# A change to a kernel

A Trainium2 kernel in Tile for eight cores. Each change is traced through the code before it is run; then its result is given, and at the end why.

## The inputs

From the reference program:

~~~python
kernel_name = 'mk_adaln_d1_jaxref_r4_26d60f'
~~~

The reference program's inputs, by name, type and shape, before any split over the cores:

~~~text
L0_attn_X: bfloat16 [2, 1024, 512]
L0_attn_W_in: bfloat16 [512, 1536]
L0_attn_b_in: bfloat16 [1536]
L0_attn_W_out: bfloat16 [512, 512]
L0_attn_b_out: bfloat16 [512]
L0_attn_gamma: bfloat16 [512]
L0_attn_beta: bfloat16 [512]
L0_ffn_gate_w: bfloat16 [512, 8]
L0_ffn_w_gate: bfloat16 [8, 512, 352]
L0_ffn_w_up: bfloat16 [8, 512, 352]
L0_ffn_w_down: bfloat16 [8, 352, 512]
L0_ffn_sw_gate: bfloat16 [512, 704]
L0_ffn_sw_up: bfloat16 [512, 704]
L0_ffn_sw_down: bfloat16 [704, 512]
L0_c: bfloat16 [2, 512]
L0_wmod: bfloat16 [512, 3072]
~~~

## The kernel

This version passes the check below.

~~~python
import numpy as np
import ml_dtypes
import concourse.bass as bass
from concourse import mybir
AF = mybir.ActivationFunctionType
ALU = mybir.AluOpType
F32 = mybir.dt.float32
BF = mybir.dt.bfloat16
U32 = mybir.dt.uint32
GROUPS = [list(range(8))]
def input_shard_spec():
    return {
        "L0_attn_X": ("core_a", ("core_b", "hbm"), None),
        "L0_c": ("core_a", None),
    }
def _core_table():
    tab = np.zeros((8, 128, 544), np.float32)
    inv = 1.0 / 10000.0 ** (np.arange(0, 256, 2, dtype=np.float32) / np.float32(256))
    for r in range(8):
        for t in range(2):
            pos = (r % 4) * 256 + t * 128 + np.arange(128, dtype=np.float32)
            ang = (pos[:, None] * inv[None, :]).astype(np.float32)
            tab[r, :, t * 128 : (t + 1) * 128] = np.cos(ang)
            tab[r, :, 256 + t * 128 : 256 + (t + 1) * 128] = np.sin(ang)
        b = r // 4
        tab[r, :, 512 + 16 * b : 512 + 16 * b + 16] = 1.0
    return tab.astype(ml_dtypes.bfloat16)
def _shared_table():
    tab = np.zeros((128, 512), np.float32)
    tab[:, 0:128] = np.eye(128)
    tab[:, 128:256] = np.triu(np.ones((128, 128)), 1)
    tab[:, 256:384] = 1.0
    tab[:, 384:512] = np.arange(128)[None, :]
    return tab.astype(ml_dtypes.bfloat16)
def kernel(tc, ins, outs):
    nc = tc.nc
    X, Win, b_in = ins["L0_attn_X"], ins["L0_attn_W_in"], ins["L0_attn_b_in"]
    Wout, b_out = ins["L0_attn_W_out"], ins["L0_attn_b_out"]
    gamma, beta = ins["L0_attn_gamma"], ins["L0_attn_beta"]
    c_in, wmod = ins["L0_c"], ins["L0_wmod"]
    out = outs[0]
    core_tab = nc.inline_tensor(_core_table(), name="core_tab")
    sh_tab = nc.inline_tensor(_shared_table(), name="sh_tab")
    def sync_after(later, earlier):
        tc.add_manual_dep(
            later.ins, earlier.ins.name,
            mybir.DependencyInfo(mybir.DependencyClass.Sync, mybir.DependencyReason.DATA),
            reason="loads behind the exchange",
        )
    with (
        tc.sbuf_pool(name="w", bufs=1) as wp,
        tc.psum_pool(name="ps", bufs=4) as pp,
        tc.psum_pool(name="kv", bufs=4) as kvp,
    ):
        def bank(dt=F32):
            return pp.tile([128, 512 if dt == F32 else 1024], dt, tag="ps", name="ps")
        def kbank():
            return kvp.tile([128, 512], F32, tag="kv", name="kv")
        engs = {mybir.EngineType.PE, mybir.EngineType.Activation, mybir.EngineType.DVE, mybir.EngineType.Pool, mybir.EngineType.SP}
        with tc.sbuf_pool(name="a", bufs=1) as ap, tc.sbuf_pool(name="r", bufs=2) as rp, tc.manual_schedule(engines=engs):
            x = ap.tile([128, 2, 512], BF, name="x")
            xv = X[0].rearrange("(t p) d -> p t d", p=128)
            cT = ap.tile([128, 4], BF, name="cT")
            nc.scalar.dma_start(out=cT[:], in_=c_in[0, :].rearrange("(p j) -> p j", j=4))
            for t in range(2):
                nc.sync.dma_start(out=x[:, t, :], in_=xv[:, t, :])
            sht = wp.tile([128, 512], BF, name="sht")
            nc.scalar.dma_start(out=sht[:], in_=sh_tab[:, :])
            wms = [ap.tile([128, 4, n], BF, name=f"wm{i}") for i, n in enumerate((1024, 512, 1024, 512))]
            wmo = (0, 1024, 1536, 2560)
            def wmcol(i):
                g = (0, 0, 1, 2, 2, 3)[i]
                return wms[g], i * 512 - wmo[g]
            wmv = wmod[:, :].rearrange("(p j) n -> p j n", j=4)
            for j in range(2):
                nc.sync.dma_start(out=wms[0][:, 2 * j : 2 * j + 2, :], in_=wmv[:, 2 * j : 2 * j + 2, 0:1024])
            winq = ap.tile([128, 4, 512], BF, name="winq")
            win = [ap.tile([128, 1024], BF, name=f"win{k}") for k in range(4)]
            winv = Win[:, :].rearrange("(k p) n -> p k n", p=128)
            nc.sync.dma_start(out=win[0][:], in_=winv[:, 0, 512:1536])
            nc.sync.dma_start(out=wms[1][:], in_=wmv[:, :, 1024:1536])
            for k in range(1, 4):
                nc.sync.dma_start(out=win[k][:], in_=winv[:, k, 512:1536])
            pid = nc.sync.partition_id()
            tab = ap.tile([128, 544], BF, name="tab")
            nc.sync.dma_start(out=tab[:], in_=core_tab[bass.ds(pid, 1), :, :].rearrange("o p n -> p (o n)"))
            nc.sync.dma_start(out=winq[:], in_=winv[:, :, 0:512])
            wout = ap.tile([128, 4, 512], BF, name="wout")
            nc.sync.dma_start(out=wout[:, 0:2, :], in_=Wout[0:256, :].rearrange("(p k) n -> p k n", k=2))
            nc.sync.dma_start(out=wout[:, 2:4, :], in_=Wout[256:512, :].rearrange("(k p) n -> p k n", p=128))
            nc.sync.dma_start(out=wms[2][:], in_=wmv[:, :, 1536:2560])
            late = []
            swg = wp.tile([128, 4, 1408], BF, name="swg")
            nc.sync.dma_start(out=swg[:, :, 0:704], in_=ins["L0_ffn_sw_gate"][:, :].rearrange("(k p) n -> p k n", p=128))
            heat = ap.tile([128, 512], BF, name="heat")
            nc.vector.memset(heat[:], 0.0)
            warm = ap.tile([1, 2], F32, name="warm")
            nc.vector.memset(warm[:], 0.0)
            nc.scalar.activation(warm[:, 1:2], warm[:, 0:1], AF.Silu)
            nhalf = ap.tile([128, 2], F32, name="nhalf")
            nc.vector.memset(nhalf[:], -0.5)
            gbt = ap.tile([128, 4, 33], BF, name="gbt")
            nc.vector.memset(gbt[:], 0.0)
            inv512 = ap.tile([128, 1], BF, name="inv512")
            nc.vector.memset(inv512[:], 1.0 / 512)
            ms = ap.tile([128, 2, 33], BF, name="ms")
            nc.vector.memset(ms[:], 0.0)
            one4 = ap.tile([1, 132], BF, name="one4")
            nc.vector.memset(one4[:], 1.0)
            hot33 = ap.tile([1, 33], BF, name="hot33")
            nc.vector.memset(hot33[:], 0.0)
            nc.vector.memset(hot33[:, 32:33], 1.0)
            ef = ap.tile([128, 8], F32, name="ef")
            nc.vector.memset(ef[:], float(np.e))
            def heater(n):
                hot = bank()
                for _ in range(n):
                    nc.tensor.matmul(hot[:], heat[:, 0:128], heat[:], start=True, stop=True)
            heater(10)
            gbr = ap.tile([8, 128], BF, name="gbr")
            nc.gpsimd.dma_start(out=gbr[0:4, :], in_=gamma[:].rearrange("(k p) -> k p", p=128))
            nc.gpsimd.dma_start(out=gbr[4:8, :], in_=beta[:].rearrange("(k p) -> k p", p=128))
            brow = ap.tile([1, 1536], BF, name="brow")
            nc.gpsimd.dma_start(out=brow[:], in_=b_in[:].rearrange("(o n) -> o n", o=1))
            bor = ap.tile([1, 512], BF, name="bor")
            nc.gpsimd.dma_start(out=bor[:], in_=b_out[:].rearrange("(o n) -> o n", o=1))
            gw = ap.tile([128, 4, 8], BF, name="gw")
            nc.gpsimd.dma_start(out=gw[:], in_=ins["L0_ffn_gate_w"][:, :].rearrange("(k p) e -> p k e", p=128))
            cos = tab[:, 0:256].rearrange("p (t n) -> p t n", t=2)
            sin = tab[:, 256:512].rearrange("p (t n) -> p t n", t=2)
            amask = tab[:, 512:544].rearrange("p (s c) -> p s c", s=8)
            idb = sht[:, 0:128]
            onesb = sht[:, 256:384]
            cs = ap.tile([128, 4], BF, name="cs")
            nc.scalar.activation(cs[:], cT[:], AF.Silu)
            csr = ap.tile([128, 4, 128], BF, name="csr")
            nc.scalar.copy(csr[:], cs[:].rearrange("p (j o) -> p j o", o=1).broadcast_to([128, 4, 128]))
            def bcast(ps, i, js):
                w, o = wmcol(i)
                for j in js:
                    nc.tensor.matmul(ps[:], csr[:, j, :], w[:, j, o : o + 512], start=j == 0, stop=j == 3)
                return ps
            def cols(ps, off, i, js, first, last):
                w, o = wmcol(i)
                for j in js:
                    for q in range(4):
                        nc.tensor.matmul(ps[:, off + q : off + q + 1], w[:, j, o + q * 128 : o + q * 128 + 128], cs[:, j : j + 1], start=first and j == 0 and q == 0, stop=last and j == 3 and q == 3)
            def plus_one(ps, off):
                nc.tensor.matmul(ps[:, off : off + 4], one4[:, 0:128], one4[:, 128:132], start=False, stop=False)
            def rstd(mv, name):
                v = ap.tile([128, 2], F32, name=name + "v")
                r = ap.tile([128, 2], F32, name=name + "r")
                nc.vector.tensor_scalar(v[:], mv[:, :, 1], 1e-5, None, op0=ALU.add)
                nc.gpsimd.tensor_tensor(r[:], v[:], nhalf[:], op=ALU.pow)
                return r
            def stats(src, name):
                mv = ap.tile([128, 2, 2], F32, name=name + "mv")
                st = rp.tile([128, 2, 6], F32, name="st")
                for t in range(2):
                    nc.vector.bn_stats(st[:, t, :], src[:, t, :])
                for t in range(2):
                    nc.vector.bn_aggr(mv[:, t, :], st[:, t, :])
                return mv, rstd(mv, name)
            mv1, r1 = stats(x, "s1")
            pgb = bank(BF)
            nc.tensor.transpose(pgb[:, 0:8], gbr[:], idb[0:8, 0:8])
            pcol = bank()
            cols(pcol, 4, 1, (0, 1), True, False)
            cols(pcol, 0, 0, (0, 1), False, False)
            plus_one(pcol, 4)
            pca, psa = kbank(), kbank()
            bcast(pca, 1, (0, 1))
            bcast(psa, 0, (0, 1))
            g32 = ap.tile([128, 8], F32, name="g32")
            nc.vector.tensor_copy(g32[:], pgb[:, 0:8])
            nc.gpsimd.tensor_scalar(gbt[:, :, 0], g32[:, 0:4], -1.0, None, op0=ALU.mult)
            nc.gpsimd.tensor_copy(gbt[:, :, 32], g32[:, 4:8])
            z = ap.tile([128, 2, 512], BF, name="z", tag="t2a")
            for t in range(2):
                nc.vector.tensor_scalar(z[:, t, :], x[:, t, :], mv1[:, t, 0:1], r1[:, t : t + 1], op0=ALU.subtract, op1=ALU.mult)
            pz = []
            for kk in range(2):
                p = bank(BF)
                for t in range(2):
                    for k2 in range(2):
                        k = kk * 2 + k2
                        nc.tensor.transpose(p[:, k2 * 256 + t * 128 : k2 * 256 + t * 128 + 128], z[:, t, k * 128 : k * 128 + 128], idb)
                pz.append(p)
            cols(pcol, 4, 1, (2, 3), False, False)
            cols(pcol, 0, 0, (2, 3), False, True)
            mc = ap.tile([128, 4, 4], F32, name="mc")
            pc2 = pcol[:, 0:8].rearrange("p (a k) -> p a k", a=2)
            nc.vector.tensor_tensor(mc[:, 2:4, :], pc2, g32[:, 0:4].rearrange("p (o k) -> p o k", o=1).broadcast_to([128, 2, 4]), op=ALU.mult)
            nc.vector.tensor_copy(mc[:, 0:2, :], pc2)
            bcast(pca, 1, (2, 3))
            bcast(psa, 0, (2,))
            nc.tensor.matmul(psa[:], one4[:, 0:128], bor[:], start=False, stop=False)
            bcast(psa, 0, (3,))
            hg = ap.tile([128, 4, 256], BF, name="hg", tag="t2d")
            hT = ap.tile([128, 4, 256], BF, name="hT", tag="t2c")
            ca1 = ap.tile([128, 512], F32, name="ca1")
            sab = ap.tile([128, 512], F32, name="sab")
            def hmake(dst, a, b, k):
                src = pz[k // 2][:, (k % 2) * 256 : (k % 2) * 256 + 256]
                if k < 2:
                    nc.scalar.activation(dst[:, k, :], src, AF.Identity, bias=mc[:, b, k : k + 1], scale=mc[:, a, k : k + 1])
                else:
                    nc.vector.tensor_scalar(dst[:, k, :], src, mc[:, a, k : k + 1], mc[:, b, k : k + 1], op0=ALU.mult, op1=ALU.add)
            for k in range(4):
                hmake(hg, 3, 2, k)
            for k in range(4):
                hmake(hT, 1, 0, k)
            nc.scalar.activation(ca1[:], pca[:], AF.Identity, bias=1.0)
            hsq = ap.tile([128, 4, 256], BF, name="hsq", tag="t2b")
            for k in (1, 0):
                nc.vector.tensor_tensor(hsq[:, 2 * k : 2 * k + 2, :], hT[:, 2 * k : 2 * k + 2, :], hT[:, 2 * k : 2 * k + 2, :], op=ALU.mult)
            nc.vector.tensor_copy(sab[:], psa[:])
            hb = ap.tile([128, 2, 512], F32, name="hb", tag="t4a")
            def hbmake(t):
                nc.gpsimd.tensor_scalar(hb[:, t, :], x[:, t, :], mv1[:, t, 0:1], r1[:, t : t + 1], op0=ALU.subtract, op1=ALU.mult)
                nc.gpsimd.tensor_tensor(hb[:, t, :], hb[:, t, :], ca1[:], op=ALU.mult)
                nc.gpsimd.tensor_tensor(hb[:, t, :], hb[:, t, :], sab[:], op=ALU.add)
            hbmake(0)
            kv = [[kbank() for _ in range(2)] for _ in range(2)]
            sb = [bank(), bank()]
            for i in range(2):
                nc.tensor.matmul(sb[i][0:33, :], hot33[:], brow[:, 512 + i * 512 : 1024 + i * 512], start=True, stop=False)
            def split(ap2, i):
                return (
                    ap2[:, 512 * i : 512 * i + 256].rearrange("p (n e) -> p e n", e=2),
                    ap2[:, 512 * i + 256 : 512 * i + 512],
                )
            def sbrow(i, k):
                nc.tensor.matmul(sb[i][0:33, :], gbt[:, k, :], win[k][:, i * 512 : i * 512 + 512], start=False, stop=k == 3)
            def kvmm(k):
                for t in range(2):
                    for i in range(2):
                        for h, rhs in enumerate(split(win[k][:], i)):
                            nc.tensor.matmul(kv[t][i][:, h * 256 : h * 256 + 256], hg[:, k, t * 128 : t * 128 + 128], rhs, start=k == 0 and h == 0, stop=False)
            sbrow(0, 0)
            sbrow(1, 0)
            kvmm(0)
            pga = bank()
            cols(pga, 0, 2, (0, 1, 2, 3), True, True)
            gcol = ap.tile([128, 3, 4], F32, name="gcol")
            nc.vector.tensor_scalar(gcol[:, 0, :], pga[:, 0:4], 0.0, -0.5, op0=ALU.is_ge, op1=ALU.add)
            nc.scalar.activation(gcol[:, 1, :], pga[:, 0:4], AF.Abs, scale=2.0)
            nc.vector.scalar_tensor_tensor(gcol[:, 2, :], gcol[:, 1, :], 0.5, gcol[:, 0, :], op0=ALU.max, op1=ALU.mult)
            ghl = ap.tile([128, 2, 4], BF, name="ghl")
            nc.vector.tensor_copy(ghl[:, 0, :], gcol[:, 2, :])
            nc.vector.tensor_tensor(ghl[:, 1, :], gcol[:, 2, :], ghl[:, 0, :], op=ALU.subtract)
            gd = ap.tile([128, 2, 4, 128], BF, name="gd")
            for a in range(2):
                nc.vector.tensor_tensor(
                    gd[:, a, :, :],
                    ghl[:, a, :].rearrange("p (k o) -> p k o", o=1).broadcast_to([128, 4, 128]),
                    idb.rearrange("p (o n) -> p o n", o=1).broadcast_to([128, 4, 128]),
                    op=ALU.mult,
                )
            sbrow(0, 1)
            sbrow(1, 1)
            kvmm(1)
            psS = bank()
            for t in range(2):
                for m, src in ((0, hT), (1, hsq)):
                    for k2 in range(4):
                        nc.tensor.matmul(psS[:, 2 * m + t : 2 * m + t + 1], src[:, k2, t * 128 : t * 128 + 128], inv512[:], start=k2 == 0, stop=k2 == 3)
            pgr = bank()
            for a in range(2):
                nc.tensor.matmul(pgr[:], onesb, gd[:, a, :, :].rearrange("p k n -> p (k n)"), start=a == 0, stop=a == 1)
            s4 = ap.tile([128, 2, 2], F32, name="s4")
            nc.vector.tensor_copy(s4[:], psS[:, 0:4].rearrange("p (m t) -> p m t", m=2))
            msq = ap.tile([128, 2], F32, name="msq")
            nc.vector.tensor_tensor(msq[:], s4[:, 0, :], s4[:, 0, :], op=ALU.mult)
            var = ap.tile([128, 2], F32, name="var")
            nc.vector.scalar_tensor_tensor(var[:], s4[:, 1, :], 1e-5, msq[:], op0=ALU.add, op1=ALU.subtract)
            r2 = ap.tile([128, 2], F32, name="r2")
            nc.gpsimd.tensor_tensor(r2[:], var[:], nhalf[:], op=ALU.pow)
            nc.vector.tensor_copy(ms[:, :, 0], s4[:, 0, :])
            ga = ap.tile([128, 512], F32, name="ga")
            nc.scalar.copy(ga[:], pgr[:])
            gah = ap.tile([128, 512], BF, name="gah")
            nc.scalar.copy(gah[:], pgr[:])
            sbrow(0, 2)
            sbrow(1, 2)
            kvmm(2)
            sbrow(0, 3)
            sbrow(1, 3)
            kvmm(3)
            nc.vector.tensor_tensor(ms[:, :, 32], var[:], r2[:], op=ALU.mult)
            base = ap.tile([128, 2, 512], F32, name="base")
            def basemake(t):
                nc.vector.tensor_tensor(base[:, t, :], hb[:, t, :], ga[:], op=ALU.mult)
                nc.vector.tensor_tensor(base[:, t, :], base[:, t, :], x[:, t, :], op=ALU.add)
            basemake(0)
            hbmake(1)
            psM = bank()
            for t in range(2):
                nc.tensor.matmul(psM[0:33, t * 128 : t * 128 + 128], ms[:, t, :], idb, start=True, stop=True)
            sbr = ap.tile([33, 1536], BF, name="sbr")
            nc.scalar.copy(sbr[:, 512:1024], sb[0][0:33, :])
            mrows = ap.tile([33, 256], BF, name="mrows")
            nc.scalar.copy(mrows[:], psM[0:33, 0:256])
            nc.vector.tensor_copy(sbr[:, 1024:1536], sb[1][0:33, :])
            for t in range(2):
                for i in (1, 0):
                    for h, rhs in enumerate(split(sbr[:, :], 1 + i)):
                        nc.tensor.matmul(kv[t][i][:, h * 256 : h * 256 + 256], mrows[:, t * 128 : t * 128 + 128], rhs, start=False, stop=h == 1)
            sbq = bank()
            nc.tensor.matmul(sbq[0:33, :], hot33[:], brow[:, 0:512], start=True, stop=False)
            for k in range(4):
                nc.tensor.matmul(sbq[0:33, :], gbt[:, k, :], winq[:, k, :], start=False, stop=k == 3)
            qT = ap.tile([128, 4, 256], BF, name="qT")
            qsl = [slice(0, 256, 2), slice(1, 256, 2), slice(256, 384), slice(384, 512)]
            pqs = [bank(), bank()]
            for c in range(4):
                for k in range(4):
                    nc.tensor.matmul(pqs[c // 2][:, (c % 2) * 256 : (c % 2) * 256 + 256], winq[:, k, qsl[c]], hg[:, k, :], start=k == 0 and c % 2 == 0, stop=False)
            nrm = ap.tile([128, 2, 2], F32, name="nrm")
            Ps, P1s, ws = [], [], []
            for t in range(2):
                ks = ap.tile([128, 2, 512], BF, name=f"ks{t}")
                nc.scalar.copy(ks[:, 1, :], kv[t][1][:])
                nc.vector.tensor_copy(ks[:, 0, :], kv[t][0][:])
                for i in (1, 0):
                    junk = rp.tile([128, 512], BF, name="junk")
                    nc.scalar.activation(junk[:], ks[:, i, :], AF.Square, scale=2.0 if i == 0 else 1.0, accum_out=nrm[:, t, i : i + 1])
                U = rp.tile([128, 2, 128], BF, name="U")
                W = rp.tile([128, 2, 128], BF, name="W")
                P = ap.tile([128, 512], BF, name=f"P{t}")
                P1 = ap.tile([128, 128], BF, name=f"P1{t}")
                cb2 = cos[:, t : t + 1, :].broadcast_to([128, 2, 128])
                sb2 = sin[:, t : t + 1, :].broadcast_to([128, 2, 128])
                nc.vector.tensor_tensor(U[:], ks[:, :, 0:128], cb2, op=ALU.mult)
                nc.vector.tensor_tensor(W[:], ks[:, :, 128:256], sb2, op=ALU.mult)
                nc.vector.tensor_tensor(P[:], ks[:, 0, :], ks[:, 1, :], op=ALU.mult)
                nc.vector.tensor_tensor(U[:], U[:], W[:], op=ALU.subtract)
                nc.vector.tensor_tensor(P1[:], U[:, 0, :], U[:, 1, :], op=ALU.mult)
                pr = rp.tile([128, 1], F32, name="pr")
                nc.gpsimd.tensor_tensor(pr[:], nrm[:, t, 0:1], nrm[:, t, 1:2], op=ALU.mult)
                w = ap.tile([128, 2], BF, name=f"w{t}")
                nc.gpsimd.tensor_tensor(w[:, 0:1], pr[:], nhalf[:, 0:1], op=ALU.pow)
                nc.gpsimd.tensor_scalar(w[:, 1:2], w[:, 0:1], -1.0, None, op0=ALU.mult)
                Ps.append(P)
                P1s.append(P1)
                ws.append(w)
            nc.scalar.copy(sbr[:, 0:512], sbq[0:33, :])
            psA = bank()
            for c in range(4):
                terms = []
                for t in range(2):
                    P, P1, w = Ps[t], P1s[t], ws[t]
                    if c == 0:
                        terms += [(P1[:], w[:, 0:1])]
                    elif c == 1:
                        terms += [(P[:, 0:128], w[:, 0:1]), (P[:, 128:256], w[:, 0:1]), (P1[:], w[:, 1:2])]
                    else:
                        terms += [(P[:, c * 128 : c * 128 + 128], w[:, 0:1])]
                for i, (l, r) in enumerate(terms):
                    nc.tensor.matmul(psA[:, c : c + 1], l, r, start=i == 0, stop=i == len(terms) - 1)
            for c in range(4):
                nc.tensor.matmul(pqs[c // 2][:, (c % 2) * 256 : (c % 2) * 256 + 256], sbr[:, qsl[c]], mrows[:], start=False, stop=c % 2 == 1)
            amine = ap.tile([128, 4], F32, name="amine")
            woutg = ap.tile([128, 4, 512], BF, name="woutg")
            def woutmake(c):
                nc.vector.tensor_tensor(woutg[:, c, :], wout[:, c, :], gah[:], op=ALU.mult)
            basemake(1)
            woutmake(0)
            acopy = nc.vector.tensor_scalar(amine[:], psA[:, 0:4], 0.125, None, op0=ALU.add)
            aall = ap.tile([128, 8, 4], F32, name="aall")
            with tc.collective(replica_groups=GROUPS, shared_outs=[aall[:]], sems=1) as cc:
                (recv,) = cc.sems
                inc = cc.remote_dma_broadcast_einops(aall[:], amine[:], remote_sem=recv, repeat="R p f -> S p R f")
                cc.wait_inc(recv, inc, acquire=[aall[:]])
            for i in range(2):
                nc.scalar.copy(qT[:, i * 2 : i * 2 + 2, :], pqs[i][:].rearrange("p (a n) -> p a n", a=2))
            late.append(nc.sync.dma_start(out=swg[:, :, 704:1408], in_=ins["L0_ffn_sw_up"][:, :].rearrange("(k p) n -> p k n", p=128)))
            sync_after(late[0], acopy)
            swd = wp.tile([128, 6, 512], BF, name="swd")
            nc.gpsimd.memset(swd[0:64, 5, :], 0.0)
            nc.sync.dma_start(out=swd[:, 0:5, :], in_=ins["L0_ffn_sw_down"][0:640, :].rearrange("(k p) n -> p k n", p=128))
            nc.sync.dma_start(out=swd[64:128, 5, :], in_=ins["L0_ffn_sw_down"][640:704, :])
            wgu, wdn = [], []
            for e in range(8):
                g = wp.tile([128, 4, 704], BF, name=f"wgu{e}")
                d = wp.tile([128, 3, 512], BF, name=f"wdn{e}")
                nc.gpsimd.memset(d[0:32, 2, :], 0.0)
                nc.sync.dma_start(out=g[:, :, 0:352], in_=ins["L0_ffn_w_gate"][e].rearrange("(k p) n -> p k n", p=128))
                nc.sync.dma_start(out=g[:, :, 352:704], in_=ins["L0_ffn_w_up"][e].rearrange("(k p) n -> p k n", p=128))
                nc.sync.dma_start(out=d[:, 0:2, :], in_=ins["L0_ffn_w_down"][e, 0:256, :].rearrange("(k p) n -> p k n", p=128))
                nc.sync.dma_start(out=d[32:128, 2, :], in_=ins["L0_ffn_w_down"][e, 256:352, :])
                wgu.append(g)
                wdn.append(d)
                if e == 0:
                    nc.sync.dma_start(out=wms[3][:], in_=wmv[:, :, 2560:3072])
            pcol2 = bank()
            cols(pcol2, 4, 4, (0, 1, 2, 3), True, False)
            plus_one(pcol2, 4)
            cols(pcol2, 0, 3, (0, 1, 2, 3), False, True)
            mc2 = ap.tile([128, 2, 4], F32, name="mc2")
            nc.scalar.copy(mc2[:], pcol2[:, 0:8].rearrange("p (a k) -> p a k", a=2))
            gw32 = ap.tile([128, 4, 8], F32, name="gw32")
            nc.gpsimd.tensor_tensor(gw32[:], gw[:], mc2[:, 1, :].rearrange("p (k o) -> p k o", o=1).broadcast_to([128, 4, 8]), op=ALU.mult)
            gwhl = ap.tile([128, 4, 16], BF, name="gwhl")
            nc.gpsimd.tensor_copy(gwhl[:, :, 0:8], gw32[:])
            nc.gpsimd.tensor_tensor(gwhl[:, :, 8:16], gw32[:], gwhl[:, :, 0:8], op=ALU.subtract)
            sbb = ap.tile([128, 4, 128], BF, name="sbb")
            nc.gpsimd.tensor_copy(sbb[:], mc2[:, 0, :].rearrange("p (k o) -> p k o", o=1).broadcast_to([128, 4, 128]))
            heater(6)
            for c in range(1, 4):
                woutmake(c)
            am = ap.tile([128, 8, 4], F32, name="am")
            nc.vector.tensor_tensor(am[:], aall[:], amask, op=ALU.mult)
            A = ap.tile([128, 4], F32, name="A")
            nc.vector.tensor_reduce(A[:], am[:].rearrange("p s c -> p c s"), axis=mybir.AxisListType.X, op=ALU.add)
            qa = ap.tile([128, 4, 256], BF, name="qa")
            for c in range(4):
                if c == 2:
                    nc.scalar.activation(qa[:, c, :], qT[:, c, :], AF.Copy, scale=A[:, c : c + 1])
                else:
                    nc.vector.tensor_scalar(qa[:, c, :], qT[:, c, :], A[:, c : c + 1], None, op0=ALU.mult)
            x2 = wp.tile([128, 2, 512], F32, name="x2")
            mv3 = ap.tile([128, 2, 2], F32, name="mv3")
            st3 = ap.tile([128, 2, 6], F32, name="st3")
            pys = []
            for t in range(2):
                py = bank()
                for c in range(4):
                    nc.tensor.matmul(py[:], qa[:, c, t * 128 : t * 128 + 128], woutg[:, c, :], start=c == 0, stop=c == 3)
                pys.append(py)
            for t in range(2):
                nc.vector.scalar_tensor_tensor(x2[:, t, :], pys[t][:], r2[:, t : t + 1], base[:, t, :], op0=ALU.mult, op1=ALU.add)
                nc.vector.bn_stats(st3[:, t, :], x2[:, t, :])
            for t in range(2):
                nc.vector.bn_aggr(mv3[:, t, :], st3[:, t, :])
            heater(12)
            r3 = rstd(mv3, "s3")
            nmr = ap.tile([128, 2], F32, name="nmr")
            nc.vector.scalar_tensor_tensor(nmr[:], mv3[:, :, 0], -1.0, r3[:], op0=ALU.mult, op1=ALU.mult)
            z32 = ap.tile([128, 2, 512], F32, name="z32", tag="t4a")
            zh = ap.tile([128, 2, 512], BF, name="zh", tag="t2a")
            zl = ap.tile([128, 2, 512], BF, name="zl", tag="t2b")
            for t in range(2):
                nc.vector.tensor_scalar(zh[:, t, :], x2[:, t, :], mv3[:, t, 0:1], r3[:, t : t + 1], op0=ALU.subtract, op1=ALU.mult)
                nc.scalar.activation(z32[:, t, :], x2[:, t, :], AF.Identity, bias=nmr[:, t : t + 1], scale=r3[:, t : t + 1])
            zhT = ap.tile([128, 4, 256], BF, name="zhT", tag="t2c")
            zlT = ap.tile([128, 4, 256], BF, name="zlT", tag="t2d")
            h2T = wp.tile([128, 4, 256], BF, name="h2T")
            def transp(src):
                ps2 = [bank(BF), bank(BF)]
                for t in range(2):
                    for k in range(4):
                        o = (k % 2) * 256 + t * 128
                        nc.tensor.transpose(ps2[k // 2][:, o : o + 128], src[:, t, k * 128 : k * 128 + 128], idb)
                return ps2
            pzh = transp(zh)
            for k in range(4):
                src = pzh[k // 2][:, (k % 2) * 256 : (k % 2) * 256 + 256]
                if k < 2:
                    nc.scalar.activation(h2T[:, k, :], src, AF.Identity, bias=mc2[:, 0, k : k + 1], scale=mc2[:, 1, k : k + 1])
                else:
                    nc.vector.tensor_scalar(h2T[:, k, :], src, mc2[:, 1, k : k + 1], mc2[:, 0, k : k + 1], op0=ALU.mult, op1=ALU.add)
            nc.scalar.copy(zhT[:, 0:2, :], pzh[0][:, 0:512].rearrange("p (k n) -> p k n", k=2))
            nc.vector.tensor_copy(zhT[:, 2:4, :], pzh[1][:, 0:512].rearrange("p (k n) -> p k n", k=2))
            for t in range(2):
                nc.vector.tensor_tensor(zl[:, t, :], z32[:, t, :], zh[:, t, :], op=ALU.subtract)
            pzl = transp(zl)
            nc.scalar.copy(zlT[:, 0:2, :], pzl[0][:, 0:512].rearrange("p (k n) -> p k n", k=2))
            nc.vector.tensor_copy(zlT[:, 2:4, :], pzl[1][:, 0:512].rearrange("p (k n) -> p k n", k=2))
            iota8 = sht[:, 384:392]
            comb = wp.tile([128, 2, 8], F32, name="comb")
            for t in range(2):
                pl = bank()
                for k in range(4):
                    nc.tensor.matmul(pl[:, 0:8], sbb[:, k, :], gw[:, k, :], start=k == 0, stop=False)
                for k in range(4):
                    nc.tensor.matmul(pl[:, 0:8], zhT[:, k, t * 128 : t * 128 + 128], gwhl[:, k, 0:8], start=False, stop=False)
                    nc.tensor.matmul(pl[:, 0:8], zhT[:, k, t * 128 : t * 128 + 128], gwhl[:, k, 8:16], start=False, stop=False)
                    nc.tensor.matmul(pl[:, 0:8], zlT[:, k, t * 128 : t * 128 + 128], gwhl[:, k, 0:8], start=False, stop=k == 3)
                lg = rp.tile([128, 8], F32, name="lg")
                nc.vector.tensor_copy(lg[:], pl[:, 0:8])
                mx = rp.tile([128, 8], F32, name="mx")
                nc.vector.max(mx[:], lg[:])
                ix = rp.tile([128, 8], U32, name="ix")
                nc.vector.max_index(ix[:], mx[:], lg[:])
                ixf = rp.tile([128, 2], F32, name="ixf")
                nc.vector.tensor_copy(ixf[:], ix[:, 0:2])
                dl = rp.tile([128, 8], F32, name="dl")
                nc.vector.tensor_scalar(dl[:], mx[:], mx[:, 0:1], None, op0=ALU.subtract)
                ex = rp.tile([128, 8], F32, name="ex")
                nc.gpsimd.tensor_tensor(ex[:], ef[:], dl[:], op=ALU.pow)
                sm = rp.tile([128, 1], F32, name="sm")
                nc.vector.tensor_reduce(sm[:], ex[:], axis=mybir.AxisListType.X, op=ALU.add)
                rs = rp.tile([128, 1], F32, name="rs")
                nc.vector.reciprocal(rs[:], sm[:])
                tw = rp.tile([128, 2], F32, name="tw")
                nc.vector.tensor_scalar(tw[:], ex[:, 0:2], rs[:], None, op0=ALU.mult)
                o1 = rp.tile([128, 8], F32, name="o1")
                o2 = rp.tile([128, 8], F32, name="o2")
                nc.vector.tensor_scalar(o1[:], iota8, ixf[:, 0:1], tw[:, 0:1], op0=ALU.is_equal, op1=ALU.mult)
                nc.vector.tensor_scalar(o2[:], iota8, ixf[:, 1:2], tw[:, 1:2], op0=ALU.is_equal, op1=ALU.mult)
                nc.vector.tensor_tensor(comb[:, t, :], o1[:], o2[:], op=ALU.add)
            pgv = bcast(bank(), 5, range(4))
            gs = rp.tile([128, 512], F32, name="gs", tag="tmp")
            gm = rp.tile([128, 512], F32, name="gm", tag="tmp")
            gbv = wp.tile([128, 512], F32, name="gbv")
            nc.vector.tensor_scalar(gs[:], pgv[:], 0.0, -0.5, op0=ALU.is_ge, op1=ALU.add)
            nc.scalar.activation(gm[:], pgv[:], AF.Abs, scale=2.0)
            nc.vector.scalar_tensor_tensor(gbv[:], gm[:], 0.5, gs[:], op0=ALU.max, op1=ALU.mult)
        with tc.sbuf_pool(name="m", bufs=1) as ap, tc.sbuf_pool(name="mr", bufs=2) as rp:
            acc = ap.tile([128, 2, 512], F32, name="acc")
            def ffn(wg, goff, uoff, starts, wd, first, e):
                gt = rp.tile([128, 6, 256], BF, name="gt")
                for i, s in enumerate(starts):
                    pg = bank()
                    for k in range(4):
                        nc.tensor.matmul(pg[:, 0:256], wg[:, k, goff + s : goff + s + 128], h2T[:, k, :], start=k == 0, stop=k == 3)
                    for k in range(4):
                        nc.tensor.matmul(pg[:, 256:512], wg[:, k, uoff + s : uoff + s + 128], h2T[:, k, :], start=k == 0, stop=k == 3)
                    sg = rp.tile([128, 256], BF, name="sg")
                    nc.scalar.activation(sg[:], pg[:, 0:256], AF.Silu)
                    nc.vector.tensor_tensor(gt[:, i, :], sg[:], pg[:, 256:512], op=ALU.mult)
                n = len(starts)
                for t in range(2):
                    po = kbank()[:]
                    for i in range(n):
                        nc.tensor.matmul(po, gt[:, i, t * 128 : t * 128 + 128], wd[:, i, :], start=i == 0, stop=i == n - 1)
                    if first:
                        nc.scalar.copy(acc[:, t, :], po)
                    else:
                        nc.vector.scalar_tensor_tensor(acc[:, t, :], po, comb[:, t, e : e + 1], acc[:, t, :], op0=ALU.mult, op1=ALU.add)
            ffn(swg, 0, 704, [0, 128, 256, 384, 512, 576], swd, True, 0)
            for e in range(8):
                ffn(wgu[e], 0, 352, [0, 128, 224], wdn[e], False, e)
            fin = ap.tile([128, 2, 512], BF, name="fin")
            for t in range(2):
                tmp = rp.tile([128, 512], F32, name="tmp")
                nc.vector.tensor_tensor(tmp[:], acc[:, t, :], gbv[:], op=ALU.mult)
                nc.vector.tensor_tensor(fin[:, t, :], tmp[:], x2[:, t, :], op=ALU.add)
            gath = ap.tile([128, 8, 1024], BF, name="gath")
            with tc.collective(replica_groups=GROUPS, shared_outs=[gath[:]], sems=1) as cc:
                (recv,) = cc.sems
                inc = cc.remote_dma_broadcast_einops(gath[:], fin[:].rearrange("p t d -> p (t d)"), remote_sem=recv, repeat="R p f -> S p R f")
                cc.wait_inc(recv, inc, acquire=[gath[:]])
            nc.sync.dma_start(
                out=out[:, :, :].rearrange("b s d -> (b s) d").rearrange("(r t p) d -> p r t d", r=8, t=2),
                in_=gath[:].rearrange("p r (t d) -> p r t d", t=2),
            )
~~~

## The check

Each version is built for the chip and then run in the instruction-level simulator with its race detector on. The run must end, and the outputs must be finite and agree with the reference within bounds. A version can fail by a data race, a semaphore race, a deadlock, NaN or inf, wrong values, a read of memory that it has not written, or a refusal by the build. The simulator fills memory that was never written with NaN and refuses most reads of bytes that still belong to an earlier tile. Tile gives a tile its slot at its first write; tiles of one tag take their slots in the order in which the code first writes them, while other ready work may be reordered; a deadlock over slots is found when the kernel is built. The race detector takes semaphore waits and drains, with what follows from them, as order. Queue order serves between TensorE's matmuls and transposes, except in the row-tile case below; on another engine it does not order a compute instruction's write after an earlier compute instruction's read, whatever the distance. It also counts as data races, when nothing orders them, two engines on one PSUM bank and 32-partition quadrant, reads included; two matmuls from different row tiles of one tiling mode into one bank and quadrant; and two Pool instructions in which different Q7 cores both read or both write the same 16 partitions, the cores being counted from each operand's start partition. A wait on an engine's compute instruction covers its earlier compute instructions. Most reads of SBUF or PSUM bytes last written under another tensor's name are refused, padding included.

## Change 1, to the kernel above

~~~diff
--- before.py
+++ after.py
@@ -92,6 +92,10 @@
             late = []
             swg = wp.tile([128, 4, 1408], BF, name="swg")
             nc.sync.dma_start(out=swg[:, :, 0:704], in_=ins["L0_ffn_sw_gate"][:, :].rearrange("(k p) n -> p k n", p=128))
+            nc.sync.dma_start(out=swg[:, :, 704:1408], in_=ins["L0_ffn_sw_up"][:, :].rearrange("(k p) n -> p k n", p=128))
+            swd = wp.tile([128, 6, 512], BF, name="swd")
+            nc.sync.dma_start(out=swd[:, 0:5, :], in_=ins["L0_ffn_sw_down"][0:640, :].rearrange("(k p) n -> p k n", p=128))
+            nc.sync.dma_start(out=swd[64:128, 5, :], in_=ins["L0_ffn_sw_down"][640:704, :])
             heat = ap.tile([128, 512], BF, name="heat")
             nc.vector.memset(heat[:], 0.0)
             warm = ap.tile([1, 2], F32, name="warm")
@@ -175,6 +179,9 @@
             nc.vector.tensor_copy(g32[:], pgb[:, 0:8])
             nc.gpsimd.tensor_scalar(gbt[:, :, 0], g32[:, 0:4], -1.0, None, op0=ALU.mult)
             nc.gpsimd.tensor_copy(gbt[:, :, 32], g32[:, 4:8])
+            sb = [bank(), bank()]
+            for i in range(2):
+                nc.tensor.matmul(sb[i][0:33, :], hot33[:], brow[:, 512 + i * 512 : 1024 + i * 512], start=True, stop=False)
             z = ap.tile([128, 2, 512], BF, name="z", tag="t2a")
             for t in range(2):
                 nc.vector.tensor_scalar(z[:, t, :], x[:, t, :], mv1[:, t, 0:1], r1[:, t : t + 1], op0=ALU.subtract, op1=ALU.mult)
@@ -221,10 +228,8 @@
                 nc.gpsimd.tensor_tensor(hb[:, t, :], hb[:, t, :], ca1[:], op=ALU.mult)
                 nc.gpsimd.tensor_tensor(hb[:, t, :], hb[:, t, :], sab[:], op=ALU.add)
             hbmake(0)
+            hbmake(1)
             kv = [[kbank() for _ in range(2)] for _ in range(2)]
-            sb = [bank(), bank()]
-            for i in range(2):
-                nc.tensor.matmul(sb[i][0:33, :], hot33[:], brow[:, 512 + i * 512 : 1024 + i * 512], start=True, stop=False)
             def split(ap2, i):
                 return (
                     ap2[:, 512 * i : 512 * i + 256].rearrange("p (n e) -> p e n", e=2),
@@ -240,23 +245,6 @@
             sbrow(0, 0)
             sbrow(1, 0)
             kvmm(0)
-            pga = bank()
-            cols(pga, 0, 2, (0, 1, 2, 3), True, True)
-            gcol = ap.tile([128, 3, 4], F32, name="gcol")
-            nc.vector.tensor_scalar(gcol[:, 0, :], pga[:, 0:4], 0.0, -0.5, op0=ALU.is_ge, op1=ALU.add)
-            nc.scalar.activation(gcol[:, 1, :], pga[:, 0:4], AF.Abs, scale=2.0)
-            nc.vector.scalar_tensor_tensor(gcol[:, 2, :], gcol[:, 1, :], 0.5, gcol[:, 0, :], op0=ALU.max, op1=ALU.mult)
-            ghl = ap.tile([128, 2, 4], BF, name="ghl")
-            nc.vector.tensor_copy(ghl[:, 0, :], gcol[:, 2, :])
-            nc.vector.tensor_tensor(ghl[:, 1, :], gcol[:, 2, :], ghl[:, 0, :], op=ALU.subtract)
-            gd = ap.tile([128, 2, 4, 128], BF, name="gd")
-            for a in range(2):
-                nc.vector.tensor_tensor(
-                    gd[:, a, :, :],
-                    ghl[:, a, :].rearrange("p (k o) -> p k o", o=1).broadcast_to([128, 4, 128]),
-                    idb.rearrange("p (o n) -> p o n", o=1).broadcast_to([128, 4, 128]),
-                    op=ALU.mult,
-                )
             sbrow(0, 1)
             sbrow(1, 1)
             kvmm(1)
@@ -265,9 +253,6 @@
                 for m, src in ((0, hT), (1, hsq)):
                     for k2 in range(4):
                         nc.tensor.matmul(psS[:, 2 * m + t : 2 * m + t + 1], src[:, k2, t * 128 : t * 128 + 128], inv512[:], start=k2 == 0, stop=k2 == 3)
-            pgr = bank()
-            for a in range(2):
-                nc.tensor.matmul(pgr[:], onesb, gd[:, a, :, :].rearrange("p k n -> p (k n)"), start=a == 0, stop=a == 1)
             s4 = ap.tile([128, 2, 2], F32, name="s4")
             nc.vector.tensor_copy(s4[:], psS[:, 0:4].rearrange("p (m t) -> p m t", m=2))
             msq = ap.tile([128, 2], F32, name="msq")
@@ -277,35 +262,31 @@
             r2 = ap.tile([128, 2], F32, name="r2")
             nc.gpsimd.tensor_tensor(r2[:], var[:], nhalf[:], op=ALU.pow)
             nc.vector.tensor_copy(ms[:, :, 0], s4[:, 0, :])
-            ga = ap.tile([128, 512], F32, name="ga")
-            nc.scalar.copy(ga[:], pgr[:])
-            gah = ap.tile([128, 512], BF, name="gah")
-            nc.scalar.copy(gah[:], pgr[:])
             sbrow(0, 2)
             sbrow(1, 2)
             kvmm(2)
+            nc.vector.tensor_tensor(ms[:, :, 32], var[:], r2[:], op=ALU.mult)
             sbrow(0, 3)
             sbrow(1, 3)
+            psM = bank()
+            for t in range(2):
+                nc.tensor.matmul(psM[0:33, t * 128 : t * 128 + 128], ms[:, t, :], idb, start=True, stop=True)
+            mrows = ap.tile([33, 256], BF, name="mrows")
+            nc.scalar.copy(mrows[:], psM[0:33, 0:256])
             kvmm(3)
-            nc.vector.tensor_tensor(ms[:, :, 32], var[:], r2[:], op=ALU.mult)
+            sbr = ap.tile([33, 1536], BF, name="sbr")
+            nc.scalar.copy(sbr[:, 512:1024], sb[0][0:33, :])
+            nc.vector.tensor_copy(sbr[:, 1024:1536], sb[1][0:33, :])
+            for t in range(2):
+                for i in (1, 0):
+                    for h, rhs in enumerate(split(sbr[:, :], 1 + i)):
+                        nc.tensor.matmul(kv[t][i][:, h * 256 : h * 256 + 256], mrows[:, t * 128 : t * 128 + 128], rhs, start=False, stop=h == 1)
             base = ap.tile([128, 2, 512], F32, name="base")
             def basemake(t):
                 nc.vector.tensor_tensor(base[:, t, :], hb[:, t, :], ga[:], op=ALU.mult)
                 nc.vector.tensor_tensor(base[:, t, :], base[:, t, :], x[:, t, :], op=ALU.add)
-            basemake(0)
-            hbmake(1)
-            psM = bank()
-            for t in range(2):
-                nc.tensor.matmul(psM[0:33, t * 128 : t * 128 + 128], ms[:, t, :], idb, start=True, stop=True)
-            sbr = ap.tile([33, 1536], BF, name="sbr")
-            nc.scalar.copy(sbr[:, 512:1024], sb[0][0:33, :])
-            mrows = ap.tile([33, 256], BF, name="mrows")
-            nc.scalar.copy(mrows[:], psM[0:33, 0:256])
-            nc.vector.tensor_copy(sbr[:, 1024:1536], sb[1][0:33, :])
-            for t in range(2):
-                for i in (1, 0):
-                    for h, rhs in enumerate(split(sbr[:, :], 1 + i)):
-                        nc.tensor.matmul(kv[t][i][:, h * 256 : h * 256 + 256], mrows[:, t * 128 : t * 128 + 128], rhs, start=False, stop=h == 1)
+            pga = bank()
+            cols(pga, 0, 2, (0, 1, 2, 3), True, True)
             sbq = bank()
             nc.tensor.matmul(sbq[0:33, :], hot33[:], brow[:, 0:512], start=True, stop=False)
             for k in range(4):
@@ -316,6 +297,7 @@
             for c in range(4):
                 for k in range(4):
                     nc.tensor.matmul(pqs[c // 2][:, (c % 2) * 256 : (c % 2) * 256 + 256], winq[:, k, qsl[c]], hg[:, k, :], start=k == 0 and c % 2 == 0, stop=False)
+            psA = bank()
             nrm = ap.tile([128, 2, 2], F32, name="nrm")
             Ps, P1s, ws = [], [], []
             for t in range(2):
@@ -341,51 +323,60 @@
                 w = ap.tile([128, 2], BF, name=f"w{t}")
                 nc.gpsimd.tensor_tensor(w[:, 0:1], pr[:], nhalf[:, 0:1], op=ALU.pow)
                 nc.gpsimd.tensor_scalar(w[:, 1:2], w[:, 0:1], -1.0, None, op0=ALU.mult)
-                Ps.append(P)
-                P1s.append(P1)
-                ws.append(w)
-            nc.scalar.copy(sbr[:, 0:512], sbq[0:33, :])
-            psA = bank()
-            for c in range(4):
-                terms = []
-                for t in range(2):
-                    P, P1, w = Ps[t], P1s[t], ws[t]
-                    if c == 0:
-                        terms += [(P1[:], w[:, 0:1])]
-                    elif c == 1:
-                        terms += [(P[:, 0:128], w[:, 0:1]), (P[:, 128:256], w[:, 0:1]), (P1[:], w[:, 1:2])]
-                    else:
-                        terms += [(P[:, c * 128 : c * 128 + 128], w[:, 0:1])]
-                for i, (l, r) in enumerate(terms):
-                    nc.tensor.matmul(psA[:, c : c + 1], l, r, start=i == 0, stop=i == len(terms) - 1)
+                acc_terms = [
+                    (0, P1[:], w[:, 0:1]), (1, P[:, 0:128], w[:, 0:1]), (1, P[:, 128:256], w[:, 0:1]),
+                    (2, P[:, 256:384], w[:, 0:1]), (3, P[:, 384:512], w[:, 0:1]), (1, P1[:], w[:, 1:2]),
+                ]
+                for i, (c, l, r) in enumerate(acc_terms):
+                    nc.tensor.matmul(psA[:, c : c + 1], l, r, start=t == 0 and i == 0, stop=t == 1 and i == 5)
+                if t == 0:
+                    nc.scalar.copy(sbr[:, 0:512], sbq[0:33, :])
+                    gcol = ap.tile([128, 3, 4], F32, name="gcol")
+                    nc.vector.tensor_scalar(gcol[:, 0, :], pga[:, 0:4], 0.0, -0.5, op0=ALU.is_ge, op1=ALU.add)
+                    nc.scalar.activation(gcol[:, 1, :], pga[:, 0:4], AF.Abs, scale=2.0)
+                    nc.vector.scalar_tensor_tensor(gcol[:, 2, :], gcol[:, 1, :], 0.5, gcol[:, 0, :], op0=ALU.max, op1=ALU.mult)
+                    ghl = ap.tile([128, 2, 4], BF, name="ghl")
+                    nc.vector.tensor_copy(ghl[:, 0, :], gcol[:, 2, :])
+                    nc.vector.tensor_tensor(ghl[:, 1, :], gcol[:, 2, :], ghl[:, 0, :], op=ALU.subtract)
+                    gd = ap.tile([128, 2, 4, 128], BF, name="gd")
+                    for a in range(2):
+                        nc.gpsimd.tensor_tensor(
+                            gd[:, a, :, :],
+                            ghl[:, a, :].rearrange("p (k o) -> p k o", o=1).broadcast_to([128, 4, 128]),
+                            idb.rearrange("p (o n) -> p o n", o=1).broadcast_to([128, 4, 128]),
+                            op=ALU.mult,
+                        )
+            pgr = bank()
+            for a in range(2):
+                nc.tensor.matmul(pgr[:], onesb, gd[:, a, :, :].rearrange("p k n -> p (k n)"), start=a == 0, stop=a == 1)
             for c in range(4):
                 nc.tensor.matmul(pqs[c // 2][:, (c % 2) * 256 : (c % 2) * 256 + 256], sbr[:, qsl[c]], mrows[:], start=False, stop=c % 2 == 1)
             amine = ap.tile([128, 4], F32, name="amine")
-            woutg = ap.tile([128, 4, 512], BF, name="woutg")
-            def woutmake(c):
-                nc.vector.tensor_tensor(woutg[:, c, :], wout[:, c, :], gah[:], op=ALU.mult)
-            basemake(1)
-            woutmake(0)
             acopy = nc.vector.tensor_scalar(amine[:], psA[:, 0:4], 0.125, None, op0=ALU.add)
             aall = ap.tile([128, 8, 4], F32, name="aall")
             with tc.collective(replica_groups=GROUPS, shared_outs=[aall[:]], sems=1) as cc:
                 (recv,) = cc.sems
                 inc = cc.remote_dma_broadcast_einops(aall[:], amine[:], remote_sem=recv, repeat="R p f -> S p R f")
                 cc.wait_inc(recv, inc, acquire=[aall[:]])
+            ga = ap.tile([128, 512], F32, name="ga")
+            nc.scalar.copy(ga[:], pgr[:])
+            gah = ap.tile([128, 512], BF, name="gah")
+            nc.scalar.copy(gah[:], pgr[:])
+            woutg = ap.tile([128, 4, 512], BF, name="woutg")
+            def woutmake(c):
+                nc.vector.tensor_tensor(woutg[:, c, :], wout[:, c, :], gah[:], op=ALU.mult)
             for i in range(2):
                 nc.scalar.copy(qT[:, i * 2 : i * 2 + 2, :], pqs[i][:].rearrange("p (a n) -> p a n", a=2))
-            late.append(nc.sync.dma_start(out=swg[:, :, 704:1408], in_=ins["L0_ffn_sw_up"][:, :].rearrange("(k p) n -> p k n", p=128)))
-            sync_after(late[0], acopy)
-            swd = wp.tile([128, 6, 512], BF, name="swd")
-            nc.gpsimd.memset(swd[0:64, 5, :], 0.0)
-            nc.sync.dma_start(out=swd[:, 0:5, :], in_=ins["L0_ffn_sw_down"][0:640, :].rearrange("(k p) n -> p k n", p=128))
-            nc.sync.dma_start(out=swd[64:128, 5, :], in_=ins["L0_ffn_sw_down"][640:704, :])
             wgu, wdn = [], []
             for e in range(8):
                 g = wp.tile([128, 4, 704], BF, name=f"wgu{e}")
                 d = wp.tile([128, 3, 512], BF, name=f"wdn{e}")
                 nc.gpsimd.memset(d[0:32, 2, :], 0.0)
-                nc.sync.dma_start(out=g[:, :, 0:352], in_=ins["L0_ffn_w_gate"][e].rearrange("(k p) n -> p k n", p=128))
+                if e == 0:
+                    nc.gpsimd.memset(swd[0:64, 5, :], 0.0)
+                late.append(nc.sync.dma_start(out=g[:, :, 0:352], in_=ins["L0_ffn_w_gate"][e].rearrange("(k p) n -> p k n", p=128)))
+                if e == 0:
+                    sync_after(late[0], acopy)
                 nc.sync.dma_start(out=g[:, :, 352:704], in_=ins["L0_ffn_w_up"][e].rearrange("(k p) n -> p k n", p=128))
                 nc.sync.dma_start(out=d[:, 0:2, :], in_=ins["L0_ffn_w_down"][e, 0:256, :].rearrange("(k p) n -> p k n", p=128))
                 nc.sync.dma_start(out=d[32:128, 2, :], in_=ins["L0_ffn_w_down"][e, 256:352, :])
@@ -406,8 +397,9 @@
             nc.gpsimd.tensor_tensor(gwhl[:, :, 8:16], gw32[:], gwhl[:, :, 0:8], op=ALU.subtract)
             sbb = ap.tile([128, 4, 128], BF, name="sbb")
             nc.gpsimd.tensor_copy(sbb[:], mc2[:, 0, :].rearrange("p (k o) -> p k o", o=1).broadcast_to([128, 4, 128]))
-            heater(6)
-            for c in range(1, 4):
+            heater(2)
+            basemake(0)
+            for c in range(4):
                 woutmake(c)
             am = ap.tile([128, 8, 4], F32, name="am")
             nc.vector.tensor_tensor(am[:], aall[:], amask, op=ALU.mult)
@@ -419,6 +411,7 @@
                     nc.scalar.activation(qa[:, c, :], qT[:, c, :], AF.Copy, scale=A[:, c : c + 1])
                 else:
                     nc.vector.tensor_scalar(qa[:, c, :], qT[:, c, :], A[:, c : c + 1], None, op0=ALU.mult)
+            basemake(1)
             x2 = wp.tile([128, 2, 512], F32, name="x2")
             mv3 = ap.tile([128, 2, 2], F32, name="mv3")
             st3 = ap.tile([128, 2, 6], F32, name="st3")
@@ -428,11 +421,16 @@
                 for c in range(4):
                     nc.tensor.matmul(py[:], qa[:, c, t * 128 : t * 128 + 128], woutg[:, c, :], start=c == 0, stop=c == 3)
                 pys.append(py)
+            jx = ap.tile([128, 512], BF, name="jx")
+            e3 = ap.tile([128, 2], F32, name="e3")
             for t in range(2):
                 nc.vector.scalar_tensor_tensor(x2[:, t, :], pys[t][:], r2[:, t : t + 1], base[:, t, :], op0=ALU.mult, op1=ALU.add)
-                nc.vector.bn_stats(st3[:, t, :], x2[:, t, :])
-            for t in range(2):
-                nc.vector.bn_aggr(mv3[:, t, :], st3[:, t, :])
+            nc.scalar.activation(jx[:], x2[:, 0, :], AF.Identity, scale=1.0 / 512, accum_out=mv3[:, 0, 0:1])
+            nc.scalar.activation(jx[:], x2[:, 0, :], AF.Square, scale=float(512**-0.5), accum_out=e3[:, 0:1])
+            nc.vector.bn_stats(st3[:, 1, :], x2[:, 1, :])
+            nc.vector.tensor_tensor(e3[:, 1:2], mv3[:, 0, 0:1], mv3[:, 0, 0:1], op=ALU.mult)
+            nc.vector.bn_aggr(mv3[:, 1, :], st3[:, 1, :])
+            nc.vector.tensor_tensor(mv3[:, 0, 1:2], e3[:, 0:1], e3[:, 1:2], op=ALU.subtract)
             heater(12)
             r3 = rstd(mv3, "s3")
             nmr = ap.tile([128, 2], F32, name="nmr")
@@ -442,7 +440,6 @@
             zl = ap.tile([128, 2, 512], BF, name="zl", tag="t2b")
             for t in range(2):
                 nc.vector.tensor_scalar(zh[:, t, :], x2[:, t, :], mv3[:, t, 0:1], r3[:, t : t + 1], op0=ALU.subtract, op1=ALU.mult)
-                nc.scalar.activation(z32[:, t, :], x2[:, t, :], AF.Identity, bias=nmr[:, t : t + 1], scale=r3[:, t : t + 1])
             zhT = ap.tile([128, 4, 256], BF, name="zhT", tag="t2c")
             zlT = ap.tile([128, 4, 256], BF, name="zlT", tag="t2d")
             h2T = wp.tile([128, 4, 256], BF, name="h2T")
@@ -460,6 +457,8 @@
                     nc.scalar.activation(h2T[:, k, :], src, AF.Identity, bias=mc2[:, 0, k : k + 1], scale=mc2[:, 1, k : k + 1])
                 else:
                     nc.vector.tensor_scalar(h2T[:, k, :], src, mc2[:, 1, k : k + 1], mc2[:, 0, k : k + 1], op0=ALU.mult, op1=ALU.add)
+            for t in range(2):
+                nc.scalar.activation(z32[:, t, :], x2[:, t, :], AF.Identity, bias=nmr[:, t : t + 1], scale=r3[:, t : t + 1])
             nc.scalar.copy(zhT[:, 0:2, :], pzh[0][:, 0:512].rearrange("p (k n) -> p k n", k=2))
             nc.vector.tensor_copy(zhT[:, 2:4, :], pzh[1][:, 0:512].rearrange("p (k n) -> p k n", k=2))
             for t in range(2):
~~~

### Trace

1. Hunks in order.
- Loads of `swg` up and of `swd` move ahead of the exchange on the SP queue.
- `sb = [bank(), bank()]` and its two `hot33` x `brow` matmuls move from after `hbmake(0)` to before `z`; tag "ps", 4 slots.
- `hbmake(1)` moves up on Pool.
- The `pga`/`gcol`/`gd` block and the `pgr` matmuls leave the kv section.
- `ms[:, :, 32]`, `psM` and `mrows` move ahead of `kvmm(3)`; the sbr copies follow it; `pga` comes after the kv finish.
- `psA` becomes one accumulation group fed inside the t loop; `gcol`, `ghl` and `gd` go in at t == 0, with `gd` on Pool.
- `ga`, `gah`, `woutg` move after the collective.
- `swd`'s memset moves into e == 0, and `sync_after` now hangs on expert 0's gate load.
- `heater(2)`; `basemake` and `woutmake` move later.
- Statistics for t = 0 of x2 go to ScalarE with `jx` and `e3`; z32 moves after h2T.

2. Early loads. `swd` now gets its DMAs first, on `[:, 0:5, :]` and `[64:128, 5, :]`, and later the Pool memset on `[0:64, 5, :]`. The three regions are disjoint and together cover 128 x 6 x 512. Both names are written before `ffn(swg, ...)` reads them. `late[0]` is still a DMA and `acopy` is traced before it. Nothing is left unwritten.

3. Slots of tag "ps": who holds the four banks at each first write? The opening order is `hot`, `pgb`, `pcol`, `sb[0]`, `sb[1]`, `pz[0]`, `pz[1]`, `psS`, `psM`. The tiles `hot`, `pgb`, `pcol`, `sb[0]` take slots 0, 1, 2, 3. `sb[1]` needs a release: `heater(10)` has finished with `hot` and nobody reads it, so `sb[1]` takes slot 0. `pz[0]` needs another: `pgb` is read only by `tensor_copy(g32[:], pgb[:, 0:8])`, which is traced earlier and depends only on the transpose, so slot 1 comes free.

4. `pz[1]` is next. Held at that point are `pcol` (slot 2), `sb[0]` (3), `sb[1]` (0) and `pz[0]` (1). Which of these can be released before `pz[1]`'s first transpose?
- `sb[0]` and `sb[1]` are read only by the `sbr` copies, after `sbrow(0, 3)` and `sbrow(1, 3)`. Those matmuls stand far behind `pz[1]` in TensorE's code order, so neither bank comes free.
- `pz[0]` is read by `hmake(hg, 3, 2, k)` and `hmake(hT, 1, 0, k)`, whose scale and bias are `mc`. `mc` is made from `pc2`, a view of `pcol`.
- `pcol` is released after the two `mc` writes, which need the complete sums. Those sums include `cols(pcol, 4, 1, (2, 3), False, False)` and `cols(pcol, 0, 0, (2, 3), False, True)`, TensorE instructions written after the loop that transposes into `pz[1]`.

5. Can the `cols` matmuls go ahead of `pz[1]`'s transposes? They have no data dependence on `pz[1]`, so a free scheduler could place them first. The section is, however, opened with `tc.manual_schedule(engines=engs)`, and `engs` lists PE, Activation, DVE, Pool and SP. By its name and its list, that leaves each engine in written order. Its definition is not printed; the placement of the heaters and of partial `cols` and `bcast` calls only makes sense if the written order is kept. With TensorE in order the cycle is: `pz[1]` transposes wait for a slot; the nearest slot is `pcol`'s or `pz[0]`'s; both wait for `mc`; `mc` waits for `cols(..., (2, 3))`; those stand behind the `pz[1]` transposes.

6. Does the count contradict the passing code? There `sb` was first written after the hmakes. Its opening order is `hot`, `pgb`, `pcol`, `pz[0]`, `pz[1]`: `pz[0]` takes slot 3 and `pz[1]` takes `hot`'s slot 0. `sb[0]` then takes `pgb`'s slot and `sb[1]` takes `pcol`'s. That order fits four slots with TensorE strictly in code order. The change makes five tiles live at once: `pcol`, two `sb` and two `pz`.

7. Later slots. `psA`'s first write at t = 0 finds `pga`, `sbq`, `pqs[0]` and `pqs[1]` live. The copy `sbr[:, 0:512]` from `sbq` is on ScalarE and the `gcol` reads of `pga` are on VectorE and ScalarE; none needs `psA`, so a slot frees without TensorE. `pgr` then takes the other one. That place does not close a cycle.

8. `psA` flags. `start` is true only at t == 0, i == 0; by the Trainium skill's PSUM page, `first_mm` clears the bits over the bank and the quadrants written, so the later columns' first matmuls overwrite and then accumulate. Twelve terms give the same sums as before.

9. `gd` on Pool takes SBUF operands `ghl` and `idb`, legal for that engine. `basemake` names `ga` in a closure and is called only after `ga` is written. `e3` and `mv3[:, 0, :]` are written by ScalarE accumulators and VectorE before `rstd` is called; the mean uses scale 1/512 and the square scale 512**-0.5, so mean and E[x²] are right. `st3[:, 0, :]` is no longer read. `jx` is written twice and never read.

10. Weighing. The values, operands and moved reads stand. The slot shortage at `pz[1]` is met at build time, before any data is computed, and it is certain if TensorE keeps its written order; only a free reordering of `cols` would open it. The forecast is a deadlock over the slots of tag "ps".

Verdict before the run: it deadlocks (chance of passing: 14 in 100).

### Result

The version deadlocked.

~~~text
concourse.bass_interp.DeadlockException: Deadlock detected!
Tile ps_245 (needed by I-246, InstMatmult from kernel.py::194) is waiting for a slot of tag 'ps' (without tag= or offset=, a tile's tag is its name) of pool 'ps' (bufs=4); all of that tag's slots are held by ps_205, ps_233, ps_234, ps_240.
If the tiles on a line above must be live at the same time, raise bufs= for their tag or give some of them another tag.
Core 0, ins I-247, InstMatmult from kernel.py::194 deadlocked waiting for instruction I-246, InstMatmult from kernel.py::194 to start in instruction I-247
Core 0, ins I-248, InstMatmult from kernel.py::194 deadlocked waiting for instruction I-246, InstMatmult from kernel.py::194 to start in instruction I-248
Core 0, ins I-250, InstMatmult from kernel.py::151 deadlocked waiting for instruction I-249, InstMatmult from kernel.py::194 to start in instruction I-250
Core 0, ins I-251, InstMatmult from kernel.py::151 deadlocked waiting for instruction I-250, InstMatmult from kernel.py::151 to start in instruction I-251
Core 0, ins I-252, InstMatmult from kernel.py::151 deadlocked waiting for instruction I-250, InstMatmult from kernel.py::151 to start in instruction I-252
Core 0, ins I-252, InstMatmult from kernel.py::151 deadlocked waiting for instruction I-251, InstMatmult from kernels/tile_own_7
~~~

## Trying a fix

Steps 4 and 5 found this fault: tile ps_245, needed by I-246, is pz[1], and holders ps_205, ps_233, ps_234, ps_240 match pcol, sb[0], sb[1], pz[0]. The sb matmuls can follow the last cols into pcol; behind psa's bcasts they still precede hmake. The message is cut.

~~~diff
--- before.py
+++ after.py
@@ -180,7 +180,4 @@
             nc.gpsimd.tensor_scalar(gbt[:, :, 0], g32[:, 0:4], -1.0, None, op0=ALU.mult)
             nc.gpsimd.tensor_copy(gbt[:, :, 32], g32[:, 4:8])
-            sb = [bank(), bank()]
-            for i in range(2):
-                nc.tensor.matmul(sb[i][0:33, :], hot33[:], brow[:, 512 + i * 512 : 1024 + i * 512], start=True, stop=False)
             z = ap.tile([128, 2, 512], BF, name="z", tag="t2a")
             for t in range(2):
@@ -204,4 +201,7 @@
             nc.tensor.matmul(psa[:], one4[:, 0:128], bor[:], start=False, stop=False)
             bcast(psa, 0, (3,))
+            sb = [bank(), bank()]
+            for i in range(2):
+                nc.tensor.matmul(sb[i][0:33, :], hot33[:], brow[:, 512 + i * 512 : 1024 + i * 512], start=True, stop=False)
             hg = ap.tile([128, 4, 256], BF, name="hg", tag="t2d")
             hT = ap.tile([128, 4, 256], BF, name="hT", tag="t2c")
~~~

With sb later, pz[0] and pz[1] need only the slots of sb's old place and of hot or pgb. sb[0] and sb[1] then take the slots of pgb and pcol, whose readers need no later TensorE work. psS and psM follow the two pz tiles. The remaining risk is psA, whose slot comes from pga or sbq through reads written after its first matmul; those reads are on other engines, so no cycle is expected. Chance of passing: 82 in 100.

The patched version passed the check.

The pass confirms that no cycle over the slots of tag "ps" remains, `psA`'s included, and that the outputs agree with the reference; the patched version was not run on a chip. The patch cures the fault. It gives up the early place of both `sb` starts, though by count `sb[0]` alone could have stayed before `z`; `sb[1]`'s start now waits for the `mc` reads of `pcol`. The change's other hunks were not tested alone.

## Why change 1 failed

Tile gives a tile its slot at its first write, and a slot comes free after the last use of the tile that holds it; the check's text gives the first part, and the message bears out the second. Before the change, both `sb` tiles were first written after the `mc` writes that read `pcol`, so `pgb` and `pcol` could give up their slots without any TensorE work queued behind those writes.

On a chip. The build stops while the instructions are being ordered, so no program exists and nothing reaches a chip.

The trace in hindsight. The forecast was right. Steps 4 and 5 decided it and hold. Step 5 inferred the written order on TensorE from the name `manual_schedule` and the `engs` list; the message's chain, in which I-250 waits for I-249 to start, bears the inference out. Step 6's count of the earlier kernel agrees with its pass. The lines that steps 7 to 9 cleared are untouched by the patch and stand in the patched version, which passed.

To carry over. When a tile's first write moves earlier in a hand-ordered section, list the tiles of its tag still live at that write and at each later first write, and check that the slot needed there can come free without any instruction queued behind that write on its engine.
